# A change to a kernel

A Trainium2 kernel in raw Bass. Each change is traced through the code before it is run; then its result is given, and at the end why.

## The inputs

The reference program's inputs, by name, type and shape:

~~~text
L0_attn_a_x: float32 [16, 256, 128]
L0_attn_a_w_in: float32 [384, 128]
L0_attn_a_b_in: float32 [384]
L0_attn_a_w_out: float32 [128, 128]
L0_attn_a_b_out: float32 [128]
L0_attn_b_W_x: float32 [128, 96]
L0_attn_b_W_dt: float32 [64, 128]
L0_attn_b_b_dt: float32 [128]
L0_attn_b_A_log: float32 [128, 16]
L0_attn_b_D: float32 [128]
L0_attn_b_W_out: float32 [128, 128]
L0_attn_b_b_out: float32 [128]
L0_ffn_gate_w: float32 [128, 8]
L0_ffn_w1: float32 [8, 128, 512]
L0_ffn_w2: float32 [8, 512, 128]
~~~

## The kernel

This version passes the check below. Parts that the changes do not touch are left out, as marked.

~~~python
from contextlib import ExitStack
import concourse.bass as bass
from concourse import mybir
P = 128
F32 = mybir.dt.float32
F32R = mybir.dt.float32r
U32 = mybir.dt.uint32
I32 = mybir.dt.int32
ALU = mybir.AluOpType
ACT = mybir.ActivationFunctionType
AX = mybir.AxisListType
LN_EPS = 1e-5
SCAN_EPS = 1e-12
class Progress:
    def __init__(self, sem, events):
        self.sem, self.events, self.told = sem, events, 0
    def at(self, event, b):
        return self.sem, b * len(self.events) + (self.events.index(event) + 1)
    def done(self, event):
        assert self.events[self.told % len(self.events)] == event, (event, self.events[self.told % len(self.events)])
        self.told += 1
        return self.sem, 1
class Runs:
    def __init__(self, sem, events):
        self.sem, self.events, self.told = sem, events, 0
        self.flat = [(r, e) for r, names in enumerate(events) for e in names]
    def at(self, event, r):
        return self.sem, self.flat.index((r, event)) + 1
    def done(self, event, r):
        assert self.flat[self.told] == (r, event), (self.flat[self.told], r, event)
        self.told += 1
        return self.sem, 1
# ... lines 33 to 37 left out
    def at(self, event, b):
        return self.of(event).at(event, b)
    def done(self, event):
        return self.of(event).done(event)
def moe_hybrid_kernel(nc, x, wqkT, wvT, b_qk, b_v, woT, b_o, W_x, W_dt, b_dt, A_logT, D_skip, W_out, b_out2,
                      gate_w, w1, w2, out):
    NSEQ, L, D = x.shape
    T = L // P
    H = 16
    DH = D // H
    E, _, FF = w1.shape
    FC = FF // P
    R = W_dt.shape[0]
    N = A_logT.shape[0] // D
    SCALE = float(DH) ** -0.5
    assert D == P and T == 2 and FC == 4 and E == 8 and N == 16
# ... lines 54 to 57 left out
    group_of = {ly: [(g, q) for g, n in enumerate(sizes) for q in range(n)] for ly, sizes in GROUPS.items()}
# ... lines 59 to 62 left out
    def blocks_of(ly, g):
        return (slots_of(ly, g) * P - E) // P + E
    def late(b):
        return b >= LATE
# ... lines 67 to 70 left out
    NBS = [blocks_of(*run) for run in RUNS]
    FIRST = [sum(NBS[:r]) for r in range(len(RUNS))]
    NSLOTS = [slots_of(*run) for run in RUNS]
    NB = max(NBS)
    STORES = [-(-n // 4) for n in NBS]
    SEGS = sorted(set(NSLOTS))
    RING = 6
    ZEROS = 2 * -(-NB // (4 * RING))
    CHUNK = [sum(STORES[:r]) for r in range(len(RUNS))]
    EARLY = [RUNS.index(run) for run in ((2, 1), (2, 3), (2, 4))]
# ... lines 81 to 90 stand in the diff
    with ctx:
        def sb(name, shape, dt=F32):
            return ctx.enter_context(nc.sbuf_tensor(name, shape, dt))
        def bank(name):
# ... lines 95 to 107 stand in the diff
        ln_eps = sb("ln_eps", [P, 1])
        scan_eps = sb("scan_eps", [P, 1])
        wqk_s = sb("wqk_s", [P, HG, 2, P])
        wv_s = sb("wv_s", [P, P])
        bqk_s = sb("bqk_s", [P, HG, 2])
# ... lines 113 to 116 left out
        wx_s = sb("wx_s", [P, R + 2 * N])
        wdt_s = sb("wdt_s", [R, P])
        bdt_s = sb("bdt_s", [P, P])
        Abc = sb("Abc", [P, N * D])
        D_s = sb("D_s", [P, P])
        wout_s = sb("wout_s", [P, P])
        bout_s = sb("bout_s", [P, P])
        gate_s = sb("gate_s", [P, E])
# ... lines 125 to 142 left out
        u_s = sb("u_s", [P, T, P])
        uT = sb("uT", [P, L])
        yTs = sb("yTs", [P, L])
        dlrT = sb("dlrT", [R, L])
        bc_b = sb("bc_b", [P, 2, T, 2 * N])
        dneg = sb("dneg", [P, T, P])
        delta = sb("delta", [P, T, P])
        du_b = sb("du_b", [P, 2, T, P])
        Rs_b = sb("Rs_b", [P, 2, T, P])
# ... lines 152 to 160 stand in the diff
        p_rs = sb("p_rs", [P, T])
        xnT = {1: sb("p_xnT", [P, L]), 2: sb("q_xnT", [P, L])}
        q_st = sb("q_st", [P, T, 6])
        q_mv = sb("q_mv", [P, T, 2])
        q_lv = sb("q_lv", [P, T])
        q_rs = sb("q_rs", [P, T])
        xnb, top, topi, eb, gbuf, pos, tw = ({} for _ in range(7))
        for ly in (1, 2):
# ... lines 169 to 171 left out
            eb[ly] = sb(f"eb{ly}", [P, len(GROUPS[ly]), NB], I32)
# ... lines 173 to 179 left out
        hot_b = sb("hot", [P, E * GTM * K])
        inc_b = sb("inc", [P, E * GTM * K])
        rk_b = sb("rk", [P, E * GTM * K])
        gt = sb("gt", [P, E, E])
        nb = sb("nb", [P, E])
        iend = sb("iend", [P, E])
        ist = sb("ist", [P, E])
        posf = sb("posf", [P, GTM * K])
        le = sb("le", [P, NB, E])
        cnt = sb("cnt", [P, NB])
# ... lines 190 to 194 left out
        wcat = nc.dram_tensor("wcat", [E, P, 2 * FF], F32).ap()
        xg = [nc.dram_tensor(f"xg{n}", [NB * P, P], F32).ap() for n in range(2)]
# ... lines 197 to 199 left out
        sc = [bank(f"sc_bank{n}") for n in range(4)]
        late_bank = [sc[0][:, 0:512], sc[1][:, 0:512]]
        ma = bank("mix_bank")
# ... lines 203 to 206 left out
        c_pool, c_dve, c_act = sem("const_pool"), sem("const_dve"), sem("const_act")
# ... lines 208 to 218 left out
        def round_of(half, later=0):
# ... lines 220 to 232 left out
        attn_dve = Parts(Progress(sem("attn_ln_dve"), ["st0", "stats0", "stats1", "xn0", "xn"]),
                         Progress(sem("attn_qk_dve"), [f"qk{g}" for g in range(HG)]),
                         Progress(sem("attn_v_dve"), ["v"]),
                         Progress(sem("attn_max_dve"), [f"max{r}" for r in rounds]),
                         Progress(sem("attn_sum_dve"), ["rz", "attsum", "o"]),
                         Progress(sem("attn_out_dve"), ["x1"]))
        attn_act = Parts(Progress(sem("attn_ln_act"), ["ln", "rstd"]),
                         Progress(sem("attn_qk_act"), ["xnT"] + [f"qk{g}" for g in range(HG)]),
                         Progress(sem("attn_exp_act"), [f"exp{r}" for r in rounds]),
                         Progress(sem("attn_out_act"), ["oT"]))
        attn_pe = Parts(Progress(sem("attn_qk_pe"), ["xnT"] + [f"qk{g}" for g in range(HG)]),
                        Progress(sem("attn_v_pe"), ["v"]),
                        Progress(sem("attn_score_pe"), [f"score{r}" for r in rounds]),
                        Progress(sem("attn_out_pe"), ["oT", "out"]))
# ... lines 247 to 253 stand in the diff
                         Progress(sem("scan_exp_act"), ["E0"] + [e for k in chunks for e in [f"L{k}"] + ([f"E{k + 1}"] if k + 1 < CHUNKS else [])
                                                                 + [f"r{k}"]]),
                         Progress(sem("scan_yT_act"), ["yT"]))
        scan_pe = Parts(Progress(sem("scan_pe"), ["uT", "xdbl", "dpre", "R"]),
                        Progress(sem("scan_sum_pe"), [f"S{k}" for k in chunks]),
                        Progress(sem("scan_out_pe"), ["yT", "out"]))
        late_pe = Progress(sem("late_pe"), [f"Y{k}" for k in chunks] + ["out"])
        late_pool = Progress(sem("late_pool"), [f"F{k}" for k in chunks])
# ... lines 262 to 268 stand in the diff
            prep_dve[ly] = Parts(Progress(sem(f"prep{ly}_dve"), ["st0", "stats0", "stats1", "xn0", "xn"]),
                                 Progress(sem(f"prep{ly}_top_dve"), ["top0", "top1", "topi"]))
            prep_act[ly] = Parts(Progress(sem(f"prep{ly}_act"), ["ln", "rstd"]), Progress(sem(f"prep{ly}_xnT_act"), ["xnT"]))
            prep_pe[ly] = Progress(sem(f"prep{ly}_pe"), ["xnT", "lg"])
            route_dve[ly] = Progress(sem(f"route{ly}_dve"), ROUTE)
            route_act[ly] = Progress(sem(f"route{ly}_act"), ["texp"])
            route_pe[ly] = Progress(sem(f"route{ly}_pe"), ["cnt"])
            comb_dve[ly] = Progress(sem(f"comb{ly}_dve"), ["k0", "x"])
# ... lines 277 to 300 left out
        head, tail_a, front, middle, tail_s = ({} for _ in range(5))
# ... lines 302 to 308 left out
        def final_at(n, half, later=0):
            return [b for p, h, bs in FINAL for b in bs if (n - p) * HALVES + half - h == later]
        def prepared(n):
            early = tail_s.get(n - 1)
            return [(b, 0) for b in [early] if b is not None and not late(b)] + [(b, 3) for b in [tail_s.get(n)] if b is not None and late(b)]
        def routed(n):
            return [(ly, group_of[ly][b][0]) for ly, b in [(1, tail_a.get(n))] + [(2, b) for b, _ in prepared(n)]
# ... lines 316 to 318 left out
        def run_events(n, half):
            events = []
            for r, run in enumerate(RUNS):
# ... lines 322 to 335 left out
        def wait_latest(eng, *uses):
            for progress, event, b in uses:
                if has(b):
                    eng.wait_ge(*progress.at(event, b))
                    return
# ... lines 341 to 348 left out
        def qk_bank(b, g):
            return ma if alone(b) else (ma, mp)[g % 2]
        def by_expert(t, ly, g):
            return t[:, 0:E * slots_of(ly, g)].rearrange("p (e j) -> p e j", e=E)
        def exp_slot(k):
            return rings[:, k % SLOTS]
# ... lines 355 to 361 stand in the diff
            def load_block_weights(r, b):
                ly = RUNS[r][0]
                n = FIRST[r] + b
                if n >= WR:
                    before, at = block_at(n - WR)
                    sp.wait_ge(*run_pe.at(f"dn{at}", before))
                e = sp.value_load(eb[ly][0:1, RUNS[r][1], b:b + 1], min_val=0, max_val=E - 1)
# ... lines 369 to 393 left out
            for e in range(E):
# ... lines 395 to 397 left out
            sp.wait_ge(c_pool, CONSTS)
            for o in range(0, NB, 4 * RING):
                n = min(4 * RING, NB - o)
                for v in xg_v:
                    sp.dma_start(v[:, o:o + n], stage[:, 0:n]).then_inc(s_zero, 16)
            sp.wait_ge(w_cat, 16 * 2 * E)
# ... lines 404 to 433 left out
        W_SCAN = 16 * 7
        @block.gpsimd
        def _(pool):
            for dst, src in ((wx_s, W_x), (wdt_s, W_dt), (wout_s, W_out)):
# ... lines 438 to 447 stand in the diff
            for b in range(NB):
                pool.memset(iotab[:, b:b + 1], float(b)).then_inc(c_pool, 1)
            for n in SEGS:
                pool.memset(seg[n][:, :, 0:1], 0.0).then_inc(c_pool, 1)
                pool.memset(seg[n][:, :, 1:], 1.0).then_inc(c_pool, 1)
# ... lines 453 to 465 stand in the diff
                pool.wait_ge(s_xin[b], 16)
                pool.wait_ge(*attn_dve.at("xn", b))
                pool.tensor_tensor(X[:, b], X[:, b], bo_s[:].unsqueeze(1).broadcast_to([P, T, P]),
                                   ALU.add).then_inc(*attn_pool.done("xb"))
            def scan_exponents(b, k):
                c, s, _ = quarter(k)
                Rs = Rs_b[:, b % 2]
                if k == 0:
                    pool.wait_ge(*scan_act.at("R", b))
                if k < SLOTS:
                    wait_latest(pool, (scan_dve, f"P{k + SLOTS}", b - 1))
                else:
                    pool.wait_ge(*scan_dve.at(f"P{k - SLOTS}", b))
# ... lines 479 to 520 stand in the diff
                    pool.wait_ge(*route_dve[ly].at("pos", g))
                    if r >= 2:
                        for j in range(max(STORES[r - 2] - RING, 0), STORES[r - 2]):
                            pool.wait_ge(*stage_loaded(r - 2, j))
                    else:
# ... lines 526 to 539 left out
            def phase(n):
                a, c, cm, ct, cn = (m.get(p) for m, p in ((head, n), (front, n), (middle, n), (tail_s, n), (front, n + 1)))
                if n == 0:
                    pool.wait_ge(c_act, 1)
                    pool.tensor_scalar(Abc[:], Abc[:], -1.0, None, ALU.mult).then_inc(c_pool, 1)
                    pool.wait_ge(c_pool, CONSTS + 1)
                for half in range(HALVES):
                    if half == 0 and a is not None:
                        attn_residual(a)
                    if half % 2 == 0 and half >= 2 and cm is not None:
                        pool.wait_ge(*scan_dve.at(f"P{half // 2 - 1}", cm))
                    if half % 2 == 0 and half // 2 + 1 < CHUNKS and cm is not None:
                        scan_exponents(cm, half // 2 + 1)
                    if half == 14 and c is not None:
# ... lines 554 to 573 stand in the diff
                        spread = HALVES if cm is not None else 1
                        for m in range(half * total // spread, min((half + 1) * total // spread, total)):
                            scatter_rows(ly, g, m)
                    if cn is not None and half in GATHER_HALVES:
                        gather_rows(1, cn, half - GATHER_HALVES[0])
# ... lines 579 to 583 left out
        def _(act):
            act.preload_act_table_set("natural_log_exp_and_others")
            act.wait_ge(c_pool, CONSTS)
# ... lines 587 to 591 left out
            def attn_xnT(b):
                act.wait_ge(*attn_pe.at("xnT", b))
                act.activation(a_xnT[:], ma[:, 0:L], ACT.Copy).then_inc(*attn_act.done("xnT"))
# ... lines 595 to 603 left out
            def attn_exp(b, r):
                act.wait_ge(*attn_dve.at(f"max{r}", b))
                s = sc[round_bank(b, r)]
# ... lines 607 to 613 left out
            def scan_uT(b):
                act.wait_ge(*scan_pe.at("uT", b))
                act.activation(uT[:], ma[:, 0:L], ACT.Copy).then_inc(*scan_act.done("uT"))
            def scan_xdbl(b):
                act.wait_ge(*scan_pe.at("xdbl", b))
                act.activation(dlrT[:], ma[0:R, 0:L], ACT.Copy).then_inc(*scan_act.done("dlr"))
                wait_latest(act, (scan_dve, f"X{CHUNKS - 1}", b - 2))
                act.activation(bc_b[:, b % 2], ma[:, L:L + T * 2 * N].rearrange("p (c n) -> p c n", c=T),
                               ACT.Copy).then_inc(*scan_act.done("bc"))
            def scan_softplus(b):
                act.wait_ge(*scan_dve.at("dneg", b))
                act.activation(dneg[:], dneg[:], ACT.Exp).then_inc(*scan_act.done("exp"))
                act.wait_ge(*scan_act.at("exp", b))
                act.activation(dneg[:], dneg[:], ACT.Ln, bias=ones[:, 0:1]).then_inc(*scan_act.done("log"))
            def scan_R(b):
                act.wait_ge(*scan_pe.at("R", b))
                wait_latest(act, (scan_pool, f"arg{CHUNKS - 1}", b - 2))
                act.activation(Rs_b[:, b % 2], ma[:, 0:T * P].rearrange("p (c d) -> p c d", c=T),
                               ACT.Copy).then_inc(*scan_act.done("R"))
            def scan_E(b, k):
                act.wait_ge(*scan_pool.at(f"arg{k}", b))
                act.activation(exp_slot(k), exp_slot(k), ACT.Exp).then_inc(*scan_act.done(f"E{k}"))
            def scan_L(b, k):
                act.wait_ge(*scan_act.at(f"E{k}", b))
# ... lines 638 to 644 stand in the diff
                act.activation(rec_slot(k), rec_slot(k), ACT.Exp, scale=-1.0).then_inc(*scan_act.done(f"r{k}"))
            def scan_yT(b):
                act.wait_ge(*scan_pe.at("yT", b))
                act.activation(yTs[:], ma[:, 0:L], ACT.Copy).then_inc(*scan_act.done("yT"))
            def late_yT(b):
                act.wait_ge(*late_pe.at("Y7", b - LATE))
                act.activation(yTs[:], late_bank[b % 2][:, 0:L], ACT.Copy).then_inc(*late_act.done("yT"))
# ... lines 652 to 668 left out
            def phase(n):
                a, at, c, cm, ct = (m.get(n) for m in (head, tail_a, front, middle, tail_s))
                for half in range(HALVES):
# ... lines 672 to 677 left out
                    if half == 2 and c is not None:
                        rstd(scan_act, scan_dve, c, s_mv, s_lv, s_rs)
# ... lines 680 to 688 left out
                    if half == 6 and ct is not None and late(ct):
                        late_yT(ct)
                    if half == 9 and ct is not None and late(ct):
# ... lines 692 to 729 left out
        def _(dve):
            dve.wait_ge(c_pool, CONSTS)
            dve.tensor_reduce(copy_rows[:], ident[:].rearrange("p (j r d) -> p r j d", j=HG, d=DH), AX.XY,
                              ALU.add).then_inc(c_dve, 1)
            dve.wait_ge(w_attn, W_ATTN)
            dve.tensor_scalar(wqk_s[:, :, 0, :], wqk_s[:, :, 0, :], SCALE, None, ALU.mult).then_inc(c_dve, 1)
            dve.tensor_scalar(bqk_s[:, :, 0], bqk_s[:, :, 0], SCALE, None, ALU.mult).then_inc(c_dve, 1)
            dve.wait_ge(c_dve, 3)
            for n in range(2):
                r = LOW_COPY[n]
                dve.tensor_scalar(bqk_m[:, :, n], bqk_s[:, :, n], copy_rows[:, r:r + 1], None, ALU.mult).then_inc(c_dve, 1)
# ... lines 741 to 748 left out
            def normalise(progress, act_progress, b, mv, rs, dst, events):
                dve.wait_ge(*act_progress.at("rstd", b))
                for c in range(T):
                    dve.tensor_scalar(dst[:, c, :], X[:, b, c, :], mv[:, c, 0:1], rs[:, c:c + 1], ALU.subtract,
                                      ALU.mult).then_inc(*progress.done(events[c]))
# ... lines 754 to 758 left out
            def attn_qk(b, g):
                dve.wait_ge(*attn_act.at(f"qk{g}", b))
                for n in range(2):
                    last = dve.scalar_tensor_tensor(out=qk[:, g, n, :], in0=qk_bank(b, g)[:, n * L:(n + 1) * L],
                                                    scalar=bqk_s[:, g, n:n + 1], in1=qk[:, g, n, :].bitcast(F32), op0=ALU.add,
                                                    op1=ALU.subtract)
                last.then_inc(*attn_dve.done(f"qk{g}"))
            def attn_v(b):
                dve.wait_ge(*attn_pe.at("v", b))
                dve.tensor_tensor(v_b[:, b % 2], mp[:, 0:T * P].rearrange("p (c d) -> p c d", c=T),
                                  bv_s[:].unsqueeze(1).broadcast_to([P, T, P]), ALU.add).then_inc(*attn_dve.done("v"))
            def attn_max(b, r):
                dve.wait_ge(*attn_pe.at(f"score{r}", b))
                dve.tensor_reduce(nmx_b[:, b % 2, :, r], sc[round_bank(b, r)][:].rearrange("p (c m) -> p c m", c=T), AX.X, ALU.max,
                                  negate=True).then_inc(*attn_dve.done(f"max{r}"))
            def attn_out(b):
# ... lines 775 to 777 left out
                dve.tensor_tensor(attsum[:], Z_b[:, b % 2], rz[:], ALU.mult).then_inc(*attn_dve.done("attsum"))
                dve.wait_ge(*attn_dve.at("attsum", b))
                v = v_b[:, b % 2].rearrange("p c (h d) -> p (c h) d", d=DH)
                dve.tensor_tensor(v, v,
                                  attsum[:].rearrange("p c h -> p (c h)").unsqueeze(2).broadcast_to([P, T * H, DH]),
                                  ALU.mult).then_inc(*attn_dve.done("o"))
            def attn_add(b):
                dve.wait_ge(*attn_pe.at("out", b))
                dve.wait_ge(*attn_pool.at("xb", b))
                dve.tensor_tensor(X[:, b], mp[:, 0:T * P].rearrange("p (c d) -> p c d", c=T), X[:, b],
                                  ALU.add).then_inc(*attn_dve.done("x1"))
            def scan_stats(b):
                dve.wait_ge(*comb_dve[1].at("x", b))
                stats(scan_dve, b, s_st, s_mv)
            def scan_norm(b):
                normalise(scan_dve, scan_act, b, s_mv, s_rs, u_s, ("u0", "u"))
            def scan_dpre(b):
                dve.wait_ge(*scan_pe.at("dpre", b))
                dve.tensor_tensor(delta[:], ma[:, 0:T * P].rearrange("p (c d) -> p c d", c=T),
                                  bdt_s[:].unsqueeze(1).broadcast_to([P, T, P]), ALU.add).then_inc(*scan_dve.done("dpre"))
                dve.wait_ge(*scan_dve.at("dpre", b))
                dve.scalar_tensor_tensor(out=dneg[:], in0=delta[:], scalar=-1.0, in1=delta[:], op0=ALU.mult,
                                         op1=ALU.min).then_inc(*scan_dve.done("dneg"))
            def scan_delta(b):
                dve.wait_ge(*scan_act.at("log", b))
                dve.scalar_tensor_tensor(out=delta[:], in0=delta[:], scalar=0.0, in1=dneg[:], op0=ALU.max,
# ... lines 804 to 812 stand in the diff
                    dve.wait_ge(*scan_dve.at("du", b))
                    wait_latest(dve, (scan_pe, f"S{CHUNKS - 1}", b - 1))
# ... lines 815 to 821 stand in the diff
                dve.wait_ge(*scan_pe.at(f"S{k}", b))
                dve.wait_ge(*scan_act.at(f"r{k}", b))
                for n in states:
                    s = slice((n % 4) * D, (n % 4 + 1) * D)
                    last = dve.scalar_tensor_tensor(out=rec_slot(k)[:, s], in0=sc[2 + k % 2][:, s], scalar=bc[:, c, N + n:N + n + 1],
                                                    in1=rec_slot(k)[:, s], op0=ALU.mult, op1=ALU.mult)
                last.then_inc(*scan_dve.done(f"X{k}"))
            def scan_add(b):
                dve.wait_ge(*(late_pe.at("out", b - LATE) if late(b) else scan_pe.at("out", b)))
                dve.wait_ge(*scan_pool.at("xb", b))
                o = late_bank[b % 2][:, L:L + T * P] if late(b) else ma[:, 0:T * P]
                dve.tensor_tensor(X[:, b], o.rearrange("p (c d) -> p c d", c=T), X[:, b],
                                  ALU.add).then_inc(*scan_dve.done("x3"))
            def prep_stats(ly, b):
                dve.wait_ge(*(attn_dve.at("x1", b) if ly == 1 else scan_dve.at("x3", b)))
# ... lines 837 to 842 left out
            def prep_top(ly, b):
# ... lines 844 to 846 left out
                for c in range(T):
                    dve.max(top[ly][:, q * T + c, :], mp[:, L + c * E:L + (c + 1) * E]).then_inc(*pr.done(f"top{c}"))
                dve.wait_ge(*pr.at("top1", b))
                dve.memset(tick[:, 2:3], 0.0)
                for c in range(T):
                    last = dve.max_index(topi[ly][:, q * T + c, :], top[ly][:, q * T + c, :], mp[:, L + c * E:L + (c + 1) * E])
                last.then_inc(*pr.done("topi"))
            def route_hot(ly, g):
# ... lines 855 to 857 left out
                dve.tensor_tensor(tdiff[:, 0:n], top[ly][:, 0:n, 0:K], top[ly][:, 0:n, 0:1].broadcast_to([P, n, K]),
                                  ALU.subtract).then_inc(*ro.done("diff"))
                dve.tensor_tensor(by_expert(hot_b, ly, g).rearrange("p e (c k) -> p e c k", k=K),
                                  topi[ly][:, 0:n, 0:K].unsqueeze(1).broadcast_to([P, E, n, K]),
                                  iota8[:].unsqueeze(2).unsqueeze(3).broadcast_to([P, E, n, K]), ALU.is_equal).then_inc(*ro.done("hot"))
            def route_weights(ly, g):
# ... lines 864 to 866 left out
                dve.tensor_reduce(tsum[:, 0:n], texp[:, 0:n], AX.X, ALU.add).then_inc(*ro.done("sum"))
# ... lines 868 to 870 left out
                dve.tensor_tensor(tw[ly][:, g, 0:n], texp[:, 0:n], trec[:, 0:n].unsqueeze(2).broadcast_to([P, n, K]),
                                  ALU.mult).then_inc(*ro.done("w"))
            def route_slots(ly, g):
# ... lines 874 to 879 left out
                dve.tensor_tensor_scan(inc_b[:, 0:n], seg[w][:].rearrange("p e j -> p (e j)"), mp[:, n:2 * n],
                                       0.0, ALU.mult, ALU.add).then_inc(*ro.done("inc"))
                dve.wait_ge(*ro.at("inc", g))
                dve.tensor_tensor(gt[:], inc[:, :, w - 1:w].broadcast_to([P, E, E]), thr[:].unsqueeze(1).broadcast_to([P, E, E]),
                                  ALU.is_gt).then_inc(*ro.done("gt"))
                dve.wait_ge(*ro.at("gt", g))
                dve.tensor_reduce(nb[:], gt[:], AX.X, ALU.add).then_inc(*ro.done("nb"))
                dve.wait_ge(*ro.at("nb", g))
                dve.tensor_tensor_scan(iend[:], ones[:, 0:E], nb[:], 0.0, ALU.mult, ALU.add).then_inc(*ro.done("iend"))
# ... lines 889 to 894 left out
                dve.scalar_tensor_tensor(out=rk, in0=ist[:].unsqueeze(2).broadcast_to([P, E, w]), scalar=float(P), in1=rk,
                                         op0=ALU.mult, op1=ALU.add).then_inc(*ro.done("a3"))
            def route_rows(ly, g):
# ... lines 898 to 901 left out
                dve.tensor_tensor(rk, rk, hot, ALU.mult).then_inc(*ro.done("a4"))
                dve.wait_ge(*ro.at("a4", g))
                dve.tensor_reduce(posf[:, 0:w], rk.rearrange("p e j -> p j e"), AX.X, ALU.add).then_inc(*ro.done("posf"))
                dve.wait_ge(*ro.at("posf", g))
                dve.tensor_scalar(pos[ly][:, g, 0:w], posf[:, 0:w], -1.0, None, ALU.add).then_inc(*ro.done("pos"))
# ... lines 907 to 909 left out
                dve.tensor_reduce(cnt[:], le[:], AX.X, ALU.add).then_inc(*ro.done("cnt"))
                dve.wait_ge(*ro.at("cnt", g))
                dve.tensor_scalar(eb[ly][:, g], cnt[:], float(E - 1), None, ALU.min).then_inc(*ro.done("eb"))
            def combine(ly, b):
                cd, (g, q) = comb_dve[ly], group_of[ly][b]
                dve.wait_ge(s_g[ly, b % 2], 16 * T * K * (b // 2 + 1))
                dve.wait_ge(*(attn_dve.at("x1", b) if ly == 1 else scan_dve.at("x3", b)))
# ... lines 917 to 937 left out
            def run_outs(n, half):
                for r, j in turns(n, half):
                    for b in pair(r, j - 1):
                        block_out(r, b)
            def phase(n):
                a, at, c, cm, ct = (m.get(n) for m in (head, tail_a, front, middle, tail_s))
                for half in range(HALVES):
# ... lines 945 to 967 left out
                    if half == 8 and ct is not None and late(ct):
                        scan_add(ct)
                        prep_stats(2, ct)
                    if half == 10 and ct is not None and late(ct):
# ... lines 972 to 981 left out
                    if half == 13 and ct is not None and not late(ct):
                        scan_add(ct)
                        prep_stats(2, ct)
                    for ly, g in routed(n):
                        if half == 13:
                            route_hot(ly, g)
                        if half == 14:
                            route_weights(ly, g)
                            route_slots(ly, g)
                        if half == 15:
# ... lines 992 to 1004 stand in the diff
                        attn_max(at, round_of(half) + HALVES)
                    run_half(n, half)
                    for b in final_at(n, half, 6):
                        combine(2, b)
            run(phase)
        @block.tensor
        def _(pe):
            pe.wait_ge(c_pool, CONSTS)
# ... lines 1013 to 1016 left out
            def transposes(dst, src, progress, event):
                for c in range(T):
                    last = pe.transpose(dst[:, c * P:(c + 1) * P], src[:, c, :], ident[:])
                last.then_inc(*progress.done(event))
            def ma_free(n):
                if n - 1 in tail_s and not late(tail_s[n - 1]):
                    pe.wait_ge(*scan_dve.at("x3", tail_s[n - 1]))
                elif n - 1 in front:
                    pe.wait_ge(*scan_act.at("R", front[n - 1]))
# ... lines 1026 to 1042 left out
            def attn_xnT(n, b):
                ma_free(n)
                pe.wait_ge(*attn_dve.at("xn", b))
                transposes(ma, a_xn, attn_pe, "xnT")
# ... lines 1047 to 1064 left out
            def attn_scores(b, rs):
# ... lines 1066 to 1071 left out
                for c in range(T):
                    for r in rs:
                        g, j = r // HG, r % HG
                        rows = slice(32 * j, 32 * j + 3 * DH)
                        last = pe.matmul(sc[round_bank(b, r)][:, c * L:(c + 1) * L], qk[rows, g, 0, c * P:(c + 1) * P], qk[rows, g, 1, :],
# ... lines 1077 to 1087 left out
                pe.wait_ge(*attn_act.at("oT", b))
                token_products(mp, oTs, wo_s, attn_pe, "out")
            def scan_uT(n, b):
                if n in head:
                    pe.wait_ge(*attn_dve.at("qk2", head[n]))
# ... lines 1093 to 1099 stand in the diff
                for c in range(T):
                    o = L + c * 2 * N
                    last = pe.matmul(ma[:, o:o + 2 * N], uT[:, c * P:(c + 1) * P], wx_s[:, R:R + 2 * N], start=True, stop=True)
# ... lines 1103 to 1114 stand in the diff
                if k >= 2:
                    pe.wait_ge(*scan_dve.at(f"X{k - 2}", b))
                elif b:
                    pe.wait_ge(*scan_dve.at(f"X{k + CHUNKS - 2}", b - 1))
# ... lines 1119 to 1144 stand in the diff
                token_products(late_bank[b % 2][:, L:L + T * P], yTs, wout_s, late_pe, "out")
            def scan_yT(n, b):
                if n in front:
                    pe.wait_ge(*scan_act.at("R", front[n]))
                elif n in head:
# ... lines 1150 to 1157 stand in the diff
            def prep_xnT(n, ly, b):
                if ly == 1:
                    if prepared(n):
                        pe.wait_ge(*prep_dve[2].at("topi", prepared(n)[0][0]))
                elif len(prepared(n)) == 2 and b == prepared(n)[1][0]:
# ... lines 1163 to 1170 left out
            def prep_logits(ly, b):
                pe.wait_ge(*prep_act[ly].at("xnT", b))
                for c in range(T):
                    last = pe.matmul(mp[:, L + c * E:L + (c + 1) * E], xnT[ly][:, c * P:(c + 1) * P], gate_s[:], start=True, stop=True)
                last.then_inc(*prep_pe[ly].done("lg"))
            def route_counts(n, ly, g):
# ... lines 1177 to 1179 left out
                w = E * slots_of(ly, g)
                h = hot_b[:, 0:w]
                pe.matmul(mp[:, 0:w], upto[:], h, start=True, stop=True)
                pe.matmul(mp[:, w:2 * w], ones[:], h, start=True, stop=True).then_inc(*route_pe[ly].done("cnt"))
            def block_T(r, b):
# ... lines 1185 to 1191 left out
                pe.transpose(hb[b % 2][:, 0:P], stage[:, stage_slot(r, b)], ident[:]).then_inc(*run_pe.done(f"T{b}", r))
            def block_up(r, b):
# ... lines 1194 to 1196 left out
                for k in range(FC):
                    f = slice(k * P, (k + 1) * P)
                    last = pe.matmul(hb[b % 2][:, f], wring[:, n % WR, 0, f], xT[:, b % 2], start=True, stop=True)
                last.then_inc(*run_pe.done(f"up{b}", r))
            def block_down(r, b):
                n = FIRST[r] + b
                pe.wait_ge(*run_act.at(f"h{b}", r))
                for k in range(FC):
                    f = slice(k * P, (k + 1) * P)
# ... lines 1206 to 1218 left out
            def phase(n):
                a, at, c, cm, ct = (m.get(n) for m in (head, tail_a, front, middle, tail_s))
# ... lines 1221 to 1276 left out
def kernel(**inputs):
# ... lines 1278 to 1282 left out
    D = a["L0_attn_a_x"].shape[-1]
# ... lines 1284 to 1315 left out
~~~

## The check

Each version is built for the chip and then run in the instruction-level simulator with its race detector on. The run must end, and the outputs must be finite and agree with the reference within bounds. A version can fail by a data race, a semaphore race, a deadlock, NaN or inf, wrong values, a read of memory that it has not written, or a refusal by the build. The simulator fills memory that was never written with NaN and refuses most reads of bytes that still belong to an earlier tile.

## Change 1, to the kernel above

~~~diff
--- before.py
+++ after.py
@@ -81,10 +81,11 @@
     WR = 4
     SCAN_FIRST = 9
     LATE = 7
-    CONSTS = 6 + 2 * E + NB + 1 + 2 * len(SEGS) + 3
+    CONSTS = 9 + 2 * E + NB + 1 + 2 * len(SEGS) + 6
     HG = 4
     LOW_COPY = (2, 1)
     CHUNKS = T * N * D // 512
+    EDGE = slice(P - 32, P)
     x_v = x.rearrange("b (c p) d -> b p c d", p=P)
     out_v = out.rearrange("b (c p) d -> b p c d", p=P)
     ctx = ExitStack()
@@ -95,13 +96,17 @@
             return ctx.enter_context(nc.psum_tensor(name, [P, 512], F32))
         def sem(name):
             return ctx.enter_context(nc.semaphore(name))
-        ident = sb("ident", [P, P])
+        ident_pad = sb("ident_pad", [P, T * P])
+        ident = ident_pad[:, 0:P]
         upto = sb("upto", [P, P])
         seg = {n: sb(f"seg{n}", [P, E, n]) for n in SEGS}
         thr = sb("thr", [P, E])
         iotab = sb("iotab", [P, NB])
         after = sb("after", [P, P])
         ones = sb("ones", [P, P])
+        upfrom = sb("upfrom", [P, P])
+        below = sb("below", [P, P])
+        flip = sb("flip", [P, P])
         iota8 = sb("iota8", [P, E])
         tick = sb("tick", [P, 3])
         copy_rows = sb("copy_rows", [P, 4])
@@ -152,9 +157,9 @@
         SLOTS, REC_SLOTS = 4, 8
         rings = sb("rings", [P, SLOTS + REC_SLOTS, 4 * D])
         Pw = sb("Pw", [P, T, N * D])
-        ysum = sb("ysum", [P, 4 * D])
+        ysum = sb("ysum", [P, T, 4 * D])
         y_b = sb("y_b", [P, 2, T, P])
-        uD_b = sb("uD_b", [P, 2, T, P])
+        uD_b = sb("uD_b", [P, 3, T, P])
         p_st = sb("p_st", [P, T, 6])
         p_mv = sb("p_mv", [P, T, 2])
         p_lv = sb("p_lv", [P, T])
@@ -247,7 +252,7 @@
         attn_pool = Progress(sem("attn_pool"), ["xb"])
         chunks = range(CHUNKS)
         scan_dve = Parts(Progress(sem("scan_dve"), ["st0", "stats0", "stats1", "u0", "u", "dpre", "dneg", "delta", "du"]),
-                         Progress(sem("scan_in_dve"), [f"P{k}" for k in chunks]),
+                         Progress(sem("scan_in_dve"), [e for k in chunks for e in ([f"P{k}"] if k % T == 0 else [f"own{k}", f"P{k}"])]),
                          Progress(sem("scan_out_dve"), [f"X{k}" for k in chunks]),
                          Progress(sem("scan_add_dve"), ["x3"]))
         scan_act = Parts(Progress(sem("scan_act"), ["ln", "rstd", "uT", "dlr", "bc", "exp", "log", "R"]),
@@ -262,7 +267,7 @@
         late_act = Progress(sem("late_act"), ["yT"])
         scan_pool = Parts(Progress(sem("scan_pool"), ["uD", "xb"]),
                           Progress(sem("scan_arg_pool"), [f"arg{k}" for k in chunks]),
-                          Progress(sem("scan_add_pool"), ["add1", "add2", "add3", "half0", "y0", "add5", "add6", "add7", "half1", "y1", "yD"]))
+                          Progress(sem("scan_add_pool"), ["add2", "add3", "add4", "add5", "add6", "half0", "y0", "add7", "half1", "y1"]))
         ROUTE = ["diff", "hot", "sum", "rec", "w", "inc", "gt", "nb", "iend", "ist", "a1", "a2", "a3", "a4", "posf", "pos", "le", "cnt", "eb"]
         prep_dve, prep_act, prep_pe, route_dve, route_act, route_pe, comb_dve = ({} for _ in range(7))
         for ly in (1, 2):
@@ -355,7 +360,8 @@
         def rec_slot(k):
             return rings[:, SLOTS + k]
         def quarter(k):
-            return k // 4, slice((k % 4) * 512, (k % 4 + 1) * 512), range((k % 4) * 4, (k % 4) * 4 + 4)
+            q = k // T
+            return k % T, slice(q * 512, (q + 1) * 512), range(q * 4, q * 4 + 4)
         block = ctx.enter_context(nc.Block())
         @block.sync
         def _(sp):
@@ -438,10 +444,13 @@
                 pool.dma_start(dst[:], src).then_inc(w_scan, 16)
             for dst, src in ((bdt_s, b_dt), (Abc, A_logT), (D_s, D_skip), (bout_s, b_out2)):
                 pool.dma_start(dst[:], src.partition_broadcast(P)).then_inc(w_scan, 16)
-            pool.memset(ident[:], 0.0).then_inc(c_pool, 1)
+            pool.memset(ident_pad[:], 0.0).then_inc(c_pool, 1)
             pool.memset(upto[:], 1.0).then_inc(c_pool, 1)
             pool.memset(after[:], 1.0).then_inc(c_pool, 1)
             pool.memset(ones[:], 1.0).then_inc(c_pool, 1)
+            pool.memset(flip[:], 0.0).then_inc(c_pool, 1)
+            pool.memset(upfrom[:], 1.0).then_inc(c_pool, 1)
+            pool.memset(below[:], 1.0).then_inc(c_pool, 1)
             for e in range(E):
                 pool.memset(iota8[:, e:e + 1], float(e)).then_inc(c_pool, 1)
                 pool.memset(thr[:, e:e + 1], float(P * e)).then_inc(c_pool, 1)
@@ -453,13 +462,19 @@
             pool.memset(stage[:], 0.0).then_inc(c_pool, 1)
             pool.memset(ln_eps[:], LN_EPS).then_inc(c_pool, 1)
             pool.memset(scan_eps[:], SCAN_EPS).then_inc(c_pool, 1)
-            pool.wait_ge(c_pool, CONSTS - 3)
+            pool.wait_ge(c_pool, CONSTS - 6)
             pool.affine_select(out=ident[:], in_=ident[:], compare_op=ALU.not_equal, fill=1.0, base=0,
                                pattern=[[-1, P]], channel_multiplier=1).then_inc(c_pool, 1)
             pool.affine_select(out=upto[:], in_=upto[:], compare_op=ALU.is_ge, fill=0.0, base=0,
                                pattern=[[1, P]], channel_multiplier=-1).then_inc(c_pool, 1)
             pool.affine_select(out=after[:], in_=after[:], compare_op=ALU.is_gt, fill=0.0, base=0,
                                pattern=[[-1, P]], channel_multiplier=1).then_inc(c_pool, 1)
+            pool.affine_select(out=flip[:], in_=flip[:], compare_op=ALU.not_equal, fill=1.0, base=1 - P,
+                               pattern=[[1, P]], channel_multiplier=1).then_inc(c_pool, 1)
+            pool.affine_select(out=upfrom[:], in_=upfrom[:], compare_op=ALU.is_ge, fill=0.0, base=0,
+                               pattern=[[-1, P]], channel_multiplier=1).then_inc(c_pool, 1)
+            pool.affine_select(out=below[:], in_=below[:], compare_op=ALU.is_gt, fill=0.0, base=0,
+                               pattern=[[1, P]], channel_multiplier=-1).then_inc(c_pool, 1)
             pool.wait_ge(w_attn, W_ATTN)
             pool.wait_ge(w_scan, W_SCAN)
             def attn_residual(b):
@@ -479,42 +494,36 @@
                 pool.tensor_tensor(exp_slot(k).rearrange("p (n d) -> p n d", d=D), Rs[:, c].unsqueeze(1).broadcast_to([P, 4, D]),
                                    Abc[:, s].rearrange("p (n d) -> p n d", d=D), ALU.mult).then_inc(*scan_pool.done(f"arg{k}"))
             def scan_sum(b, k):
-                c = k // 4
+                c = k % T
+                total = ysum[:, c]
                 pool.wait_ge(*scan_dve.at(f"X{k}", b))
-                if k % 4 == 1:
-                    if c:
-                        pool.wait_ge(*scan_pool.at("y0", b))
-                    else:
-                        wait_latest(pool, (scan_pool, "y1", b - 1))
-                    pool.tensor_tensor(ysum[:], rec_slot(k - 1), rec_slot(k), ALU.add).then_inc(*scan_pool.done(f"add{k}"))
+                if k // T == 1:
+                    wait_latest(pool, (scan_pool, f"y{c}", b - 1))
+                    pool.tensor_tensor(total, rec_slot(k - T), rec_slot(k), ALU.add).then_inc(*scan_pool.done(f"add{k}"))
                     return
-                pool.wait_ge(*scan_pool.at(f"add{k - 1}", b))
-                pool.tensor_tensor(ysum[:], ysum[:], rec_slot(k), ALU.add).then_inc(*scan_pool.done(f"add{k}"))
-                if k % 4 == 3:
+                pool.wait_ge(*scan_pool.at(f"add{k - T}", b))
+                pool.tensor_tensor(total, total, rec_slot(k), ALU.add).then_inc(*scan_pool.done(f"add{k}"))
+                if k + T >= CHUNKS:
                     pool.wait_ge(*scan_pool.at(f"add{k}", b))
-                    pool.tensor_tensor(ysum[:, 0:2 * D], ysum[:, 0:2 * D], ysum[:, 2 * D:4 * D],
+                    pool.tensor_tensor(total[:, 0:2 * D], total[:, 0:2 * D], total[:, 2 * D:4 * D],
                                        ALU.add).then_inc(*scan_pool.done(f"half{c}"))
                     pool.wait_ge(*scan_pool.at(f"half{c}", b))
                     wait_latest(pool, (scan_pe, "yT", b - 2))
-                    pool.tensor_tensor(y_b[:, b % 2, c], ysum[:, 0:D], ysum[:, D:2 * D], ALU.add).then_inc(*scan_pool.done(f"y{c}"))
+                    pool.tensor_tensor(y_b[:, b % 2, c], total[:, 0:D], total[:, D:2 * D], ALU.add).then_inc(*scan_pool.done(f"y{c}"))
             def late_fold(b, k):
                 pool.wait_ge(*scan_dve.at(f"X{k}", b))
                 pool.tensor_tensor(rec_slot(k)[:, 0:2 * D], rec_slot(k)[:, 0:2 * D], rec_slot(k)[:, 2 * D:4 * D],
                                    ALU.add).then_inc(*late_pool.done(f"F{k}"))
             def scan_rest(b):
                 pool.wait_ge(*scan_dve.at("u", b))
-                if late(b - 2):
-                    pool.wait_ge(*late_pe.at("Y7", b - 2 - LATE))
+                if late(b - 3):
+                    pool.wait_ge(*late_pe.at("Y7", b - 3 - LATE))
                 else:
-                    wait_latest(pool, (scan_pool, "yD", b - 2))
-                pool.tensor_tensor(uD_b[:, b % 2], u_s[:], D_s[:].unsqueeze(1).broadcast_to([P, T, P]),
+                    wait_latest(pool, (scan_pe, "yT", b - 3))
+                pool.tensor_tensor(uD_b[:, b % 3], u_s[:], D_s[:].unsqueeze(1).broadcast_to([P, T, P]),
                                    ALU.mult).then_inc(*scan_pool.done("uD"))
                 pool.tensor_tensor(X[:, b], X[:, b], bout_s[:].unsqueeze(1).broadcast_to([P, T, P]),
                                    ALU.add).then_inc(*scan_pool.done("xb"))
-            def scan_skip(b):
-                pool.wait_ge(*scan_pool.at("y1", b))
-                y = y_b[:, b % 2]
-                pool.tensor_tensor(y, y, uD_b[:, b % 2], ALU.add).then_inc(*scan_pool.done("yD"))
             def scatter_rows(ly, g, n):
                 r = RUNS.index((ly, g))
                 if n == 0:
@@ -554,20 +563,15 @@
                         scan_exponents(c, 0)
                     if half == 0 and ct is not None:
                         pool.wait_ge(*scan_dve.at(f"P{CHUNKS - 1}", ct))
-                    if half == 0 and ct is not None and not late(ct):
-                        scan_sum(ct, 5)
-                    if half == 2 and ct is not None and not late(ct):
-                        scan_sum(ct, 6)
-                    if half == 4 and ct is not None and not late(ct):
-                        scan_sum(ct, 7)
-                        scan_skip(ct)
+                    if half in (0, 2, 4) and ct is not None and not late(ct):
+                        scan_sum(ct, 5 + half // 2)
                     if half in (0, 2, 4) and ct is not None and late(ct):
                         late_fold(ct, 5 + half // 2)
                     if half % 2 == 0 and half >= 6 and cm is not None and late(cm):
                         late_fold(cm, half // 2 - 3)
                     if half == 6 and c is not None:
                         scan_rest(c)
-                    if half in (8, 10, 12) and cm is not None and not late(cm):
+                    if half in (10, 12, 14) and cm is not None and not late(cm):
                         scan_sum(cm, half // 2 - 3)
                     for ly, g in scatter_of(n):
                         total = slots_of(ly, g)
@@ -638,7 +642,7 @@
                 if late(b - 1):
                     act.wait_ge(*late_pe.at(f"Y{k}", b - 1 - LATE))
                 else:
-                    wait_latest(act, (scan_pool, f"add{k + (k % 4 == 0)}", b - 1))
+                    wait_latest(act, (scan_pool, f"add{k if k >= T else k + T}", b - 1))
                 act.activation(rec_slot(k), exp_slot(k), ACT.Ln, bias=scan_eps[:]).then_inc(*scan_act.done(f"L{k}"))
             def scan_r(b, k):
                 act.wait_ge(*scan_act.at(f"L{k}", b))
@@ -804,9 +808,11 @@
                                          op1=ALU.add).then_inc(*scan_dve.done("delta"))
                 dve.wait_ge(*scan_dve.at("delta", b))
                 wait_latest(dve, (scan_dve, f"P{CHUNKS - 1}", b - 2))
-                dve.tensor_tensor(du_b[:, b % 2], delta[:], u_s[:], ALU.mult).then_inc(*scan_dve.done("du"))
+                dve.tensor_tensor(du_b[:, b % 2, 0], delta[:, 0], u_s[:, 0], ALU.mult)
+                dve.wait_ge(*scan_pe.at("dpre", b))
+                dve.tensor_tensor(du_b[:, b % 2, 1], delta[:, 1], ma[:, 3 * P:4 * P], ALU.mult).then_inc(*scan_dve.done("du"))
             def scan_inputs(b, k):
-                c, _, states = quarter(k)
+                c, s, states = quarter(k)
                 bc, du = bc_b[:, b % 2], du_b[:, b % 2]
                 dve.wait_ge(*scan_act.at(f"L{k}", b))
                 if k == 0:
@@ -815,7 +821,14 @@
                 for n in states:
                     e = exp_slot(k)[:, (n % 4) * D:(n % 4 + 1) * D]
                     last = dve.scalar_tensor_tensor(out=Pw[:, c, n * D:(n + 1) * D], in0=e, scalar=bc[:, c, n:n + 1], in1=du[:, c, :], op0=ALU.mult, op1=ALU.mult)
-                last.then_inc(*scan_dve.done(f"P{k}"))
+                if c == 0:
+                    last.then_inc(*scan_dve.done(f"P{k}"))
+                    return
+                last.then_inc(*scan_dve.done(f"own{k}"))
+                dve.wait_ge(*scan_pe.at(f"S{k - 1}", b))
+                dve.wait_ge(*scan_dve.at(f"own{k}", b))
+                dve.scalar_tensor_tensor(out=Pw[EDGE, c, s], in0=sc[2 + (k - 1) % 2][EDGE], scalar=ident[EDGE, P - 1:P], in1=Pw[EDGE, c, s],
+                                         op0=ALU.mult, op1=ALU.add).then_inc(*scan_dve.done(f"P{k}"))
             def scan_weigh(b, k):
                 c, _, states = quarter(k)
                 bc = bc_b[:, b % 2]
@@ -992,13 +1005,13 @@
                             route_rows(ly, g)
                     if half == 15 and ct is not None and not late(ct):
                         prep_norm(2, ct)
-                    run_outs(n, half)
                     if half % 2 == 1 and cm is not None:
                         scan_inputs(cm, half // 2)
                     if half % 2 == 0 and half >= 4 and cm is not None:
                         scan_weigh(cm, half // 2 - 2)
                     if half in (0, 2) and ct is not None:
                         scan_weigh(ct, 6 + half // 2)
+                    run_outs(n, half)
                     if a is not None and round_of(half) >= 0:
                         attn_max(a, round_of(half))
                     if at is not None and round_of(half) + HALVES in rounds:
@@ -1093,7 +1106,8 @@
                 else:
                     ma_free(n)
                 pe.wait_ge(*scan_dve.at("u", b))
-                transposes(ma, u_s, scan_pe, "uT")
+                pe.transpose(ma[:, 0:P], u_s[:, 0, :], ident[:])
+                pe.matmul(ma[:, P:2 * P], u_s[:, 1, :], flip[:], start=True, stop=True).then_inc(*scan_pe.done("uT"))
             def scan_xdbl(b):
                 pe.wait_ge(*scan_act.at("uT", b))
                 pe.matmul(ma[0:R, 0:L], wx_s[:, 0:R], uT[:], start=True, stop=True)
@@ -1103,12 +1117,13 @@
                 last.then_inc(*scan_pe.done("xdbl"))
             def scan_dpre(b):
                 pe.wait_ge(*scan_act.at("bc", b))
+                pe.matmul(ma[:, 3 * P:4 * P], flip[:], u_s[:, 1, :], start=True, stop=True)
                 token_products(ma, dlrT, wdt_s, scan_pe, "dpre")
             def scan_R(b):
-                pe.wait_ge(*scan_dve.at("delta", b))
+                pe.wait_ge(*scan_dve.at("du", b))
                 pe.matmul(ma[:, 0:P], after[:], delta[:, 0, :], start=True, stop=False)
                 pe.matmul(ma[:, 0:P], ones[:], delta[:, 1, :], start=False, stop=True)
-                pe.matmul(ma[:, P:2 * P], after[:], delta[:, 1, :], start=True, stop=True).then_inc(*scan_pe.done("R"))
+                pe.matmul(ma[:, P:2 * P], below[:], delta[:, 1, :], start=True, stop=True).then_inc(*scan_pe.done("R"))
             def scan_sums(b, k):
                 c, s, _ = quarter(k)
                 pe.wait_ge(*scan_dve.at(f"P{k}", b))
@@ -1119,26 +1134,22 @@
                 else:
                     before, last = bank_users[2 + k][-1]
                     pe.wait_ge(*attn_act.at(f"exp{last}", before))
-                products = [(upto, Pw[:, c, s])]
-                if c == 1:
-                    products += [(ones, Pw[:, 0, s])]
-                for m, (w, v) in enumerate(products):
-                    last = pe.matmul(sc[2 + k % 2][:], w[:], v, start=(m == 0), stop=(m == len(products) - 1))
-                last.then_inc(*scan_pe.done(f"S{k}"))
+                pe.matmul(sc[2 + k % 2][:], (upto, upfrom)[c][:], Pw[:, c, s], start=True, stop=True).then_inc(*scan_pe.done(f"S{k}"))
             def late_sum(b, k):
-                c = k // 4
+                c = k % T
                 y = late_bank[b % 2][:, c * P:(c + 1) * P]
                 if k == 0:
                     if late(b - 2):
                         pe.wait_ge(*scan_dve.at("x3", b - 2))
                     else:
                         pe.wait_ge(*attn_act.at(f"exp{ROUNDS - 1}", NSEQ - 1))
-                if k % 4 == 0:
+                if k == 0:
                     pe.wait_ge(*scan_pool.at("uD", b))
-                    pe.matmul(y, uD_b[:, b % 2, c], ident[:], start=True, stop=False)
+                    pe.matmul(late_bank[b % 2][:, 0:T * P], uD_b[:, b % 3, 0], ident_pad[:], start=True, stop=False)
+                    pe.matmul(late_bank[b % 2][:, P:2 * P], uD_b[:, b % 3, 1], ident[:], start=False, stop=False)
                 pe.wait_ge(*late_pool.at(f"F{k}", b - LATE))
                 for n in range(2):
-                    last = pe.matmul(y, rec_slot(k)[:, n * D:(n + 1) * D], ident[:], start=False, stop=(k % 4 == 3 and n == 1))
+                    last = pe.matmul(y, rec_slot(k)[:, n * D:(n + 1) * D], (ident, flip)[c][:], start=False, stop=(k == CHUNKS - 1 and n == 1))
                 last.then_inc(*late_pe.done(f"Y{k}"))
             def late_proj(b):
                 pe.wait_ge(*late_act.at("yT", b - LATE))
@@ -1150,8 +1161,13 @@
                     pe.wait_ge(*attn_dve.at("qk2", head[n]))
                 else:
                     ma_free(n)
-                pe.wait_ge(*scan_pool.at("yD", b))
-                transposes(ma, y_b[:, b % 2], scan_pe, "yT")
+                pe.wait_ge(*scan_pool.at("uD", b))
+                pe.wait_ge(*scan_pool.at("y1", b))
+                for c in range(T):
+                    y = ma[:, c * P:(c + 1) * P]
+                    pe.matmul(y, uD_b[:, b % 3, c], ident[:], start=True, stop=False)
+                    last = pe.matmul(y, y_b[:, b % 2, c], (ident, flip)[c][:], start=False, stop=True)
+                last.then_inc(*scan_pe.done("yT"))
             def scan_proj(b):
                 pe.wait_ge(*scan_act.at("yT", b))
                 token_products(ma, yTs, wout_s, scan_pe, "out")
~~~

### Trace

1. Hunks, in order.
- `CONSTS` becomes 9+...+6; `EDGE` is partitions 96..127.
- `ident` becomes a view of `ident_pad` [128,256]; `upfrom`, `below` and `flip` are added.
- `ysum` gains a T axis and `uD_b` gains a third slot.
- `scan_dve` gains `own{k}` for odd k; the `scan_add_pool` events are rewritten.
- `quarter` interleaves the chunks: c = k%2, q = k//2.
- Pool: memsets, selects, `scan_sum`, `scan_rest`; `scan_skip` is removed and the halves for sums change.
- ACT: the wait in `scan_L`.
- DVE: `du` in two parts, an edge add in `scan_inputs`, `run_outs` moved later.
- PE: `scan_uT`, `scan_dpre`, `scan_R`, `scan_sums`, `late_sum`, `scan_yT`.

2. Constants. Single memsets are ident_pad, upto, after, ones, flip, upfrom, below, ln_eps and scan_eps: 9. The stage memset is the `+ 1`. Six selects follow `wait_ge(c_pool, CONSTS - 6)`, so every memset has landed before the first select. `flip` keeps 0 where row+col-127 differs from 0 and fills 1 on the antidiagonal. `below[k,m]` is 1 for m>k and `upfrom[k,m]` is 1 for k>=m. Columns 128..255 of `ident_pad` stay zero, since the select writes only `ident[:]`. The counts agree.

3. Is chunk 1 reversed consistently? With out = lhsT.T @ rhs, `matmul(ma[:, P:2P], u_s[:,1,:], flip)` gives column t the token 127-t. Hence dlrT, B, C and delta of chunk 1 are reversed. R needs the sum over later tokens: in reversed order those are k<m, which is `below`. Chunk 0 keeps `after` plus `ones` times delta 1, independent of order. The prefix sum needs reversed indices k>=m, which is `upfrom`. u itself is reversed by `matmul(ma[:, 3*P:4*P], flip, u_s[:,1,:])`, read in `du_b[..., 1]`. All agree.

4. Is column range 384..511 of `ma` safe? B and C occupied 256..319 and were read before `bc`, which the PE waits for. `start=True` clears written-bits over the bank, not data, as the Trainium skill's PSUM page states; later products write 0..255. The DVE read follows `dpre`, after the matmul in the same PE queue, whose matmuls complete in order. The next PE write into this bank is `scan_R`, which now waits `du` rather than `delta`, so neither a bank collision nor an overwrite is open. The first half of `du` has no increment, but its only printed reader is `scan_inputs`, after `du`, which rides on the later DVE instruction.

5. Carry from chunk 0. At k=1, `own1` ends the products; the DVE waits `S0` and `own1`, then does `Pw[EDGE] = sc[2][EDGE]*ident[EDGE,127] + Pw[EDGE]`. The scalar is 1 on partition 127 only. S0 row 127 is the chunk 0 total for the same four states, since `quarter(0)` and `quarter(1)` share q=0. Row 127 of reversed chunk 1 is its first token and `upfrom` includes it for every m, so the total reaches all tokens. One PSUM input, two SBUF operands starting at partition 96: legal. The event list gives P0, own1, P1, P2, own3, P3, ..., own7, P7, matching the calls.

6. Can `S{k-1}`'s bank be overwritten under this read? S2 into sc[2] waits P2, later in DVE order than P1, and X0. For k=7, S6 sits in sc[2]; the next S0 waits P0 of the next block and X6, both issued after P7. The score matmuls' own waits are left out.

7. Does waiting for `S{k-1}` in odd k deadlock? P_k is at DVE half 2k+1 and X_k at half 2k+4. P1 (half 3) needs S0, which needs P0 (half 1) and X6 of the prior block (half 0). P3 (half 7) needs S2, which needs P2 (half 5) and X0 (half 4); S1 before it needs X7 (half 2). P7 (half 15) needs S6, which needs P6 (half 13) and X4 (half 12). The printed waits have no cycle. Which half the PE issues S6 in is left out, as are the waits of the expert blocks around it. `run_outs` goes behind the scan within the half, so it now waits behind S as well; no printed line shows the PE needing that half's `run_outs` before the S concerned.

8. `scan_sum`. Calls: k=2,3,4 at halves 10,12,14; k=5,6,7 at 0,2,4 of the tail. X2 is at half 8, X5 at 14, X6 at 0, X7 at 2, so each precedes its use. Increments run add2, add3, add4, add5, add6, half0, y0, add7, half1, y1: exactly the list. add4 waits add2 and add5 waits add3 for each `total`. `ysum` reuse waits `y{c}` of b-1. `scan_L` waits add2 for slot 0, add3 for slot 1 and add{k} otherwise, the actual readers. Late blocks still use Y{k}.

9. `scan_skip` removal. Its waits were y1 and, through yD, uD. `scan_yT` now waits both `uD` and `y1`. It accumulates uD with `ident`, then y with `ident` or `flip`, restoring token order for chunk 1. The start for c=1 clears bits only after c=0's pair is complete. `uD_b` slot b%3 is rewritten after yT of b-3, or Y7 of b-3 if late; both come after the reads. `y_b` still waits yT of b-2.

10. `late_sum`. Chunks now interleave, so a second start in the bank would wipe written-bits in mid-sum. The code opens once: uD chunk 0 against `ident_pad` over 256 columns with `start=True`, writing zeros in columns 128..255 and setting their bits. uD chunk 1 and every fold then add with `start=False`. Chunk 0 columns never get a stop flag on their last product. The PSUM page states that `last_mm` has no observable effect on hardware, so on the chip the values read by `late_yT` after Y7 stand.

11. Space. Growth per partition: 512 (`ident_pad`) + 1536 (three constants) + 2048 (`ysum`) + 1024 (`uD_b`) = 5120 bytes. The total cannot be formed, as many allocations are left out.

12. Weighing. No fault was found in values, counts, banks or buffer reuse. The riskiest new access is the DVE read of `sc[2 + (k - 1) % 2][EDGE]` during the scan, closed by `dve.wait_ge(*scan_pe.at(f"S{k - 1}", b))` and, for reuse, by the next sum's wait on a later P. What remains is the unprinted PE issue order, where a deadlock would lie, and the unprinted space total. The forecast is a pass.

Verdict before the run: it passes the check (chance of passing: 77 in 100).

### Result

The version passed the check. It also gave the right result on a Trainium2 chip.

## Why change 1 passed

A near version deadlocked:

~~~text
DeadlockException: Deadlock detected!
simulate(): machine quiescent with 18 timeline(s) still parked — deadlock:
  Core 0: PL waits for PE, PE waits for ACT, ACT waits for PL.
  Core 0: PL is stuck at I-3510 (TensorTensor, kernel.py:522): scan_out_pe (Sem167) is 0 and must be >= 1. PE I-14613 (Matmult, kernel.py:1167) would add 1, but comes 36 instructions after I-14565, wh
~~~

From that version to this one (the hunks that bear on the fault; 4 others are left out):

~~~diff
--- before.py
+++ after.py
@@ -159,5 +160,5 @@
         ysum = sb("ysum", [P, T, 4 * D])
         y_b = sb("y_b", [P, 2, T, P])
-        uD_b = sb("uD_b", [P, 2, T, P])
+        uD_b = sb("uD_b", [P, 3, T, P])
         p_st = sb("p_st", [P, T, 6])
         p_mv = sb("p_mv", [P, T, 2])
@@ -516,9 +517,9 @@
             def scan_rest(b):
                 pool.wait_ge(*scan_dve.at("u", b))
-                if late(b - 2):
-                    pool.wait_ge(*late_pe.at("Y7", b - 2 - LATE))
+                if late(b - 3):
+                    pool.wait_ge(*late_pe.at("Y7", b - 3 - LATE))
                 else:
-                    wait_latest(pool, (scan_pe, "yT", b - 2))
-                pool.tensor_tensor(uD_b[:, b % 2], u_s[:], D_s[:].unsqueeze(1).broadcast_to([P, T, P]),
+                    wait_latest(pool, (scan_pe, "yT", b - 3))
+                pool.tensor_tensor(uD_b[:, b % 3], u_s[:], D_s[:].unsqueeze(1).broadcast_to([P, T, P]),
                                    ALU.mult).then_inc(*scan_pool.done("uD"))
                 pool.tensor_tensor(X[:, b], X[:, b], bout_s[:].unsqueeze(1).broadcast_to([P, T, P]),
@@ -1143,10 +1144,11 @@
                     else:
                         pe.wait_ge(*attn_act.at(f"exp{ROUNDS - 1}", NSEQ - 1))
-                if k < T:
+                if k == 0:
                     pe.wait_ge(*scan_pool.at("uD", b))
-                    pe.matmul(y, uD_b[:, b % 2, c], ident[:], start=True, stop=False)
+                    pe.matmul(late_bank[b % 2][:, 0:T * P], uD_b[:, b % 3, 0], ident_pad[:], start=True, stop=False)
+                    pe.matmul(late_bank[b % 2][:, P:2 * P], uD_b[:, b % 3, 1], ident[:], start=False, stop=False)
                 pe.wait_ge(*late_pool.at(f"F{k}", b - LATE))
                 for n in range(2):
-                    last = pe.matmul(y, rec_slot(k)[:, n * D:(n + 1) * D], (ident, flip)[c][:], start=False, stop=(k + T >= CHUNKS and n == 1))
+                    last = pe.matmul(y, rec_slot(k)[:, n * D:(n + 1) * D], (ident, flip)[c][:], start=False, stop=(k == CHUNKS - 1 and n == 1))
                 last.then_inc(*late_pe.done(f"Y{k}"))
             def late_proj(b):
@@ -1164,5 +1166,5 @@
                 for c in range(T):
                     y = ma[:, c * P:(c + 1) * P]
-                    pe.matmul(y, uD_b[:, b % 2, c], ident[:], start=True, stop=False)
+                    pe.matmul(y, uD_b[:, b % 3, c], ident[:], start=True, stop=False)
                     last = pe.matmul(y, y_b[:, b % 2, c], (ident, flip)[c][:], start=False, stop=True)
                 last.then_inc(*scan_pe.done("yT"))
~~~

The easiest place to break was the reuse of `uD_b`. The removed `scan_skip` read it on Pool, so the original kernel's wait for `yD` of b-2 was met by Pool work already queued. Now PE reads it in `scan_yT`, and reuse must wait for PE.

In the near version, with two slots, `scan_rest(b)` runs at half 6 and waits `(scan_pe, "yT", b - 2)`. Blocks run front, middle, tail, so block b-2 is likely the tail of that same phase. Its `scan_yT` first waits `scan_act.at("R", front[n])`. ACT in turn likely waits for the middle block's `arg{k}`, some of which Pool issues at later halves, behind the blocked `scan_rest`. The message shows the ring of engines: PL, PE, ACT, PL, with `scan_out_pe` at 0 needing 1, the first block's `yT`. The message names I-14565, 36 instructions before the `yT` matmul and so more than `scan_yT` prints ahead of it; PE may therefore be parked at an earlier wait on ACT than the one for `R`. The exact waits of PE and ACT are not shown, as the message is cut short.

`uD_b = sb("uD_b", [P, 3, T, P])` and `wait_latest(pool, (scan_pe, "yT", b - 3))` move the wait to a block from an earlier phase. The rule comes from the code and the message.

The near `late_sum` also started twice in one bank. By the PSUM page the second start clears chunk 0's bits, so its next fold overwrites. That fault was not run, hidden behind the deadlock.

The trace in hindsight. The forecast was right. Step 9 came nearest: "uD_b slot b%3 is rewritten after yT of b-3" is true and settles the race. It did not ask whether PE can reach that `yT` while Pool waits, the very point where the near version hung. Step 7 looked for cycles only around `S{k-1}`, and step 12 put the risk on the `EDGE` read, not on this wait. Step 10 did close the second hazard, one start per bank.

No step that the verdict rests on is false. Step 9 is loose on one point: the printed `scan_skip` waits only for `y1`, and nothing in it waits for `uD`. Recounted: 9 memsets plus the stage one, six selects, the ten `scan_add_pool` events, halves 10, 12, 14 for sums 2 to 4, 5120 bytes of growth.

Steps 6, 7 and 11 leaned on left-out lines; the pass settles the PE order and the space.

To carry over. When a buffer's last reader moves to another engine, take the reuse wait and trace whether that reader, in its new place in the phase, needs anything the waiting engine issues later; if so, an extra slot that pushes the wait to an earlier phase breaks the ring.
